# A change to a kernel

A Trainium2 kernel in raw Bass. Each change is traced through the code before it is run; then its result is given, and at the end why.

## The inputs

From the reference program:

~~~python
kernel_name = 'mk_adaln_ffn_d2_seqx_r4_870a35'
~~~

The reference program's inputs, by name, type and shape:

~~~text
x: float32 [4, 512, 512]
fside_BxSxS_0: float32 [4, 512, 512]
cond_512: float32 [4, 128]
L0_cond_w: float32 [512]
L0_cond_u: float32 [512]
L0_ffn_gate_w: float32 [16, 512]
L0_ffn_w1: float32 [16, 352, 512]
L0_ffn_w2: float32 [16, 512, 352]
L0_ffn_w3: float32 [16, 352, 512]
L0_ffn_sw1: float32 [704, 512]
L0_ffn_sw2: float32 [512, 704]
L0_ffn_sw3: float32 [704, 512]
L1_cond_w: float32 [512]
L1_cond_u: float32 [512]
L1_ffn_w1: float32 [2048, 512]
L1_ffn_b1: float32 [2048]
L1_ffn_ln_g: float32 [2048]
L1_ffn_ln_b: float32 [2048]
L1_ffn_w2: float32 [512, 2048]
L1_ffn_b2: float32 [512]
~~~

## The kernel

This version passes the check below. Parts that the changes do not touch are left out, as marked.

~~~python
from contextlib import ExitStack
import concourse.bass as bass
from concourse import mybir
P = 128
# ... lines 5 to 10 stand in the diff
AX_X = mybir.AxisListType.X
B, T, C = 4, 512, 512
CK = C // P
TT = T // P
NT = B * TT
E, TOPK = 16, 2
F = 352
FT = 3
SF = 704
SFT = 6
INNER = 2048
IK = INNER // P
NBLK = (B * T * TOPK + E * (P - 1)) // P
SLOTS = NBLK * P
PIECE = 1024
NPIECE = C * INNER // P // PIECE
# ... lines 27 to 32 stand in the diff
def f32(ap):
    return ap.bitcast(F32)
def build(nc, xT, kT, x, cond, wu, gate, sw13, sw2, w13, w2, wp, b1, lng, lnb, b2, out,
          xslots, yslots, yshared):
    with ExitStack() as ctx:
        base = nc.sbuf_base
        base += -base % 64
        top = [base]
        def region(nbytes):
            at = top[0]
            top[0] += nbytes + (-nbytes % 32)
            return at
# ... lines 45 to 51 stand in the diff
        def place(offset, tensors):
            got = []
            for name, shape, dt in tensors:
                got.append(at(name, shape, dt, offset))
                offset += size(shape, dt) + (-size(shape, dt) % 64)
            return got, offset
        def keep(name, shape, dt):
            return at(name, shape, dt, region(size(shape, dt)))
        ident = keep("ident", [P, P], F32)
# ... lines 61 to 72 left out
        wscale = keep("wscale", [P, 2], F32)
        winv = keep("winv", [P, 2, NPIECE], F32)
        A = region(2 * 4 * (2 * CK * SF + SFT * C))
        Bx = region(2 * 2 * CK * T * 4)
        Ch = region(2 * SFT * T * 4)
        D = region(NT * C * 4)
        W = region(40960)
        Y = region(2 * C * 4)
        assert top[0] <= nc.sbuf_usable_end, (top[0], nc.sbuf_usable_end)
        ratio = at("ratio", [P, B * CK, T], F32, Bx)
        wq = at("wq", [P, NW, PIECE], BF16, W)
        w1q, w2q = wq[:, 0:NPIECE], wq[:, NPIECE:NW]
        y_sb = at("y_sb", [P, 2, C], F32, Y)
        def wait(eng, sem, value):
            if type(value) is not int or value > 0:
                eng.wait_ge(sem, value)
        class Sems:
            def __init__(self, tag):
                self.tag, self.made = tag, {}
            def __getitem__(self, name):
                if name not in self.made:
                    self.made[name] = nc.alloc_semaphore(name=f"{self.tag}_{name}")
                return self.made[name]
        with ExitStack() as st:
# ... lines 97 to 101 left out
            block = st.enter_context(nc.Block())
            @block.sync
            def _(sp):
                sp.dma_start(cond_sb[:], cond).then_inc(s["small_in"], 16)
                sp.dma_start(wu_sb[:], wu).then_inc(s["small_in"], 16)
            @block.gpsimd
            def _(pool):
                pool.memset(ones[:], 1.0).then_inc(s["tables"], 1)
                pool.memset(ident[:], 0.0).then_inc(s["tables"], 1)
                pool.wait_ge(s["tables"], 2)
                pool.affine_select(out=ident[:], in_=ident[:], compare_op=ALU.not_equal, fill=1.0, base=0,
                                   pattern=[[-1, P]], channel_multiplier=1).then_inc(s["tables"], 1)
            @block.tensor
            def _(pe):
                pe.wait_ge(s["small_in"], 32)
                pe.wait_ge(s["tables"], 1)
                pe.matmul(ps_c[:, 0:B], ones[:], cond_sb[:], start=True, stop=True).then_inc(s["cond_sum"], 1)
            @block.scalar
            def _(act):
                act.wait_ge(s["small_in"], 32)
                wv = wu_sb[:].rearrange("p (l k) c -> p l k c", k=2)[:, :, 0, :]
                act.activation(ea[:], wv, ACT.Exp).then_inc(s["exp_w"], 1)
                act.wait_ge(s["exp_w"], 1)
                act.activation(ea[:], ea[:], ACT.Exp, scale=-1.0).then_inc(s["exp_w"], 1)
                act.wait_ge(s["cond_sum"], 1)
                act.activation(tf[:], ps_c[:, 0:B], ACT.Exp, scale=-1.0).then_inc(s["exp_s"], 1)
            @block.vector
            def _(dve):
                dve.wait_ge(s["exp_s"], 1)
                dve.tensor_scalar(tf[:], tf[:], 1.0, None, ALU.add).then_inc(s["tf"], 1)
                dve.wait_ge(s["tf"], 1)
                dve.reciprocal(tf[:], tf[:]).then_inc(s["tf"], 1)
# ... lines 134 to 197 left out
                dve.tensor_tensor(fw[:], fw[:], uv[:, p], ALU.add).then_inc(s["step"], 1)
# ... lines 199 to 211 left out
        with ExitStack() as st:
# ... lines 213 to 249 left out
            ps_t = st.enter_context(nc.psum_tensor("ps_t", [P, TT, P], F32))
            ps_l = st.enter_context(nc.psum_tensor("ps_l", [P, 512], F32))
            ps_u = st.enter_context(nc.psum_tensor("ps_u", [P, 2, 2, T], F32))
            ps_y = st.enter_context(nc.psum_tensor("ps_y", [P, 2, C], F32))
# ... lines 254 to 430 left out
                def step(ins):
                    ins.then_inc(s["route"], 1)
                    done[0] += 1
                    dve.wait_ge(s["route"], done[0])
# ... lines 435 to 440 left out
                    dve.tensor_tensor(probs[:], probs[:], over_experts(top_[:]), ALU.subtract).then_inc(s["centred"], 1)
# ... lines 442 to 574 left out
        with ExitStack() as st:
# ... lines 576 to 599 left out
            ps_h = st.enter_context(nc.psum_tensor("ps_h", [P, 4, P], F32))
            ps_1 = st.enter_context(nc.psum_tensor("ps_1", [P, 512], F32))
            ps_3 = st.enter_context(nc.psum_tensor("ps_3", [P, 512], F32))
            ps_o = st.enter_context(nc.psum_tensor("ps_o", [P, 2, C], F32))
# ... lines 604 to 658 left out
                def store(i, p):
                    sp.wait_ge(s["y_evicted"], i + 1)
                    sp.dma_start(yslots[ds(i * P, P)], y_sb[:, p]).then_inc(s[f"y_out{p}"], 16)
# ... lines 662 to 771 left out
            def _(dve):
# ... lines 773 to 801 left out
                    dve.tensor_tensor_scan(o, d, i_, 0.0, ALU.mult, ALU.add).then_inc(s["step"], 1)
# ... lines 803 to 824 left out
                def late(u, p, part):
# ... lines 826 to 837 left out
                        dve.tensor_tensor(fw[:], fw[:], uv[:], ALU.add).then_inc(s["step"], 1)
                        dve.wait_ge(s["step"], STEPS * u + 6)
                        dve.tensor_scalar(fw[:, 1], fw[:, 1], 1e-8, None, ALU.max).then_inc(s["step"], 1)
                    if part == 2:
                        dve.wait_ge(s["step"], STEPS * u + 7)
                        dve.reciprocal(fw[:, 1], fw[:, 1]).then_inc(s["step"], 1)
# ... lines 844 to 857 left out
                dve.memset(hid[:, F:FT * P], 0.0).then_inc(s["up_done"], 1)
                dve.memset(hid[:, 0:F], 0.0).then_inc(s["down_done"], 1)
# ... lines 860 to 868 left out
            def _(pe):
                def turn_x(i, p):
                    pe.wait_ge(s[f"rows_in{p}"], 8 * (i - p) + 16)
                    if not is_first(i):
                        pe.wait_ge(s["a_lo"], i)
                    for c in range(CK):
                        last = pe.transpose(ps_x[:, c], rows_in[:, p, c * P:(c + 1) * P], ident[:])
                    last.then_inc(s["x_turned"], 1)
                def turn_h(i):
# ... lines 878 to 880 left out
                    for f in range(FT):
                        last = pe.transpose(ps_h[:, f], hid[:, f * P:(f + 1) * P], ident[:])
                    last.then_inc(s["h_turned"], 1)
                def up(i, p, n):
                    pe.wait_ge(s["a_lo"], i + 1)
                    for c in range(CK):
                        pe.wait_ge(*lo_count(n, c))
                        for w, ps in enumerate((ps_1, ps_3)):
                            hi, lo = (buffer(v, n, c)[:, w * F:(w + 1) * F] for v in (wuh, wul))
                            for k, (l_, r_) in enumerate(((ah, hi), (ah, lo), (al, hi))):
                                last = pe.matmul(ps[:, 0:F], l_[:, p, c], r_, start=(c == 0 and k == 0),
                                                 stop=(c == CK - 1 and k == 2))
                    last.then_inc(s["up_done"], 1)
                def down(i, p, n):
                    pe.wait_ge(s["b_lo"], i + 1)
                    pe.wait_ge(s["pool_lo"], NG * n + NG)
                    if type(i) is not int or i >= 2:
                        pe.wait_ge(s["y_evicted"], i - 1)
                    for f in range(FT):
                        r = rows(f)
                        hi, lo = (buffer(v, n, f)[0:r] for v in (wdh, wdl))
                        for k, (l_, r_) in enumerate(((bh, hi), (bh, lo), (bl, hi))):
                            last = pe.matmul(ps_o[:, p], l_[0:r, f], r_, start=(f == 0 and k == 0),
                                             stop=(f == FT - 1 and k == 2))
                    last.then_inc(s["down_done"], 1)
                def turn_of(i):
                    return pe.value_load(turn[0:1, ds(i)], min_val=0, max_val=E - 1)
                def body(i, p, u, part):
# ... lines 909 to 914 left out
                        turn_h(i - 1)
                    up(i, p, n)
                    if not is_first(i):
                        down(i - 1, 1 - p, n_before)
                pe.wait_ge(s["up_done"], 1)
                turn_x(0, 0)
# ... lines 921 to 1283 stand in the diff
        return np.asarray(inputs[name])
    def by_channel(v):
        return v.reshape(B, T, CK, P).transpose(0, 2, 3, 1)
    def column(v):
        return v.reshape(CK, P).T
    def up_weights(w1, w3):
        return np.concatenate([w1, w3], axis=-2).swapaxes(-1, -2).reshape(*w1.shape[:-2], CK, P, -1)
    arrays = {
# ... lines 1292 to 1304 left out
        "b1": a("L1_ffn_b1").reshape(1, INNER),
        "lng": a("L1_ffn_ln_g").reshape(1, INNER),
        "lnb": a("L1_ffn_ln_b").reshape(1, INNER),
        "b2": a("L1_ffn_b2").reshape(1, C),
# ... lines 1309 to 1319 left out
    args.append(nc.dram_tensor("yshared", (NT, P, C), F32, kind="Internal").ap())
# ... lines 1321 to 1323 left out
~~~

## The check

Each version is built for the chip and then run in the instruction-level simulator with its race detector on. The run must end, and the outputs must be finite and agree with the reference within bounds. A version can fail by a data race, a semaphore race, a deadlock, NaN or inf, wrong values, a read of memory that it has not written, or a refusal by the build. The simulator fills memory that was never written with NaN and refuses most reads of bytes that still belong to an earlier tile.

## Change 1, to the kernel above

~~~diff
--- before.py
+++ after.py
@@ -5,6 +5,7 @@
 F32 = mybir.dt.float32
 F32R = mybir.dt.float32r
 BF16 = mybir.dt.bfloat16
+F16 = mybir.dt.float16
 I32 = mybir.dt.int32
 ALU = mybir.AluOpType
 ACT = mybir.ActivationFunctionType
@@ -27,6 +28,8 @@
 NW = 2 * NPIECE
 ROUND = 12582912.0
 EPS = 1e-5
+ROUND16 = 1536.0
+TINY = 1e-5 * EPS ** 0.5
 BR = P
 def ds(i, n=1):
     return bass.ds(i, n)
@@ -45,7 +48,7 @@
         def at(name, shape, dt, offset):
             return nc.alloc_sbuf_tensor_at(name, shape, dt, offset=offset)
         def size(shape, dt):
-            n = 2 if dt == BF16 else 4
+            n = 2 if dt in (BF16, F16) else 4
             for s in shape[1:]:
                 n *= s
             return n
@@ -921,363 +924,319 @@
                 every_block(pe, body)
                 turn_h(NBLK - 1)
                 down(NBLK - 1, (NBLK - 1) % 2, turn_of(NBLK - 1))
-        (x1, z1), end = place(A, [("x1", [P, NT, C], F32), ("z1", [P, NT, C], F32)])
-        assert end <= Bx
-        (alpha, quant1, ssq, amax1, half, minus1, consts, halfalpha, ident_b), _ = place(Y, [
-            ("alpha", [P, NT], F32), ("quant1", [P, NT], F32), ("ssq", [P, NT], F32),
-            ("amax1", [P, NT], F32), ("half", [P, NT], F32), ("minus1", [P, NT], F32),
-            ("consts", [P, 6], F32), ("halfalpha", [P, NT], F32), ("ident_b", [P, P], BF16)])
-        big, end = place(Bx, [
-            ("lng_sb", [P, INNER], F32), ("lnb_sb", [P, INNER], F32), ("b2_sb", [P, C], F32),
-            ("pre", [P, INNER], F32), ("hid5", [P, 2, INNER], F32),
-            ("moved", [P, INNER], F32), ("junk", [P, INNER], BF16), ("hq", [P, INNER], BF16),
-            ("hqT", [P, IK, P], BF16), ("moved1", [P, C], F32), ("xq", [P, C], BF16),
-            ("xqT", [P, 2, CK, P], BF16), ("out_sb", [P, 2, C], F32), ("arow", [BR, 2, P], F32R),
-            ("arows", [BR, NT, P], F32R), ("brow", [BR, INNER], F32R)])
-        lng_sb, lnb_sb, b2_sb, pre, hid5, moved, junk, hq, hqT, moved1, xq, xqT, out_sb, arow, arows, brow = big
-        assert end <= W, (end, W)
         with ExitStack() as st:
-            s = Sems("g")
-            (ya, yb, ysh, xin, sig), end = place(Ch, [
-                ("ya", [P, 2, C], F32), ("yb", [P, 2, C], F32), ("ysh", [P, 2, C], F32),
-                ("xin", [P, 2, C], F32), ("sig", [P, 2, C], F32)])
-            assert end <= D
-            (square, inv, rstd1, ia, ia_hi, winv1, acols), end = place(D, [
-                ("square", [P, C], F32), ("inv", [P, NT], F32), ("rstd1", [P, NT], F32), ("ia", [P, NT], F32),
-                ("ia_hi", [P, NT], F32R), ("winv1", [P, 1], F32), ("acols", [P, NT, BR], F32)])
-            assert end <= Bx + (W - Bx) - 4 * (NT * P + INNER), "free of arows and brow"
-            braw = at("braw", [BR, INNER], F32, W + 32768)
-            ps_r = st.enter_context(nc.psum_tensor("ps_r4", [P, 2, CK, P], F32))
-            ps_a = st.enter_context(nc.psum_tensor("ps_a", [BR, NT, P], F32))
-            PARTS = (slice(0, NT - 4), slice(NT - 4, NT))
+            s = Sems("f")
+            RING, LEAD = 4, 5
+            groups = [(t, t + 2) for t in range(0, NT, 2)]
+            group_of = {t: g for g, v in enumerate(groups) for t in range(*v)}
+            STATS = 6
+            (x1, hid5, pre, lng_sb, hq), end = place(A, [
+                ("x1", [P, NT, C], F32), ("hid5", [P, 2, INNER], F32), ("pre", [P, INNER], F32),
+                ("lng_sb", [P, INNER], F32), ("hq", [P, INNER], F16)])
+            assert end <= Bx
+            (lnb_sb, ya, yb, z1, brow, hqT, junk, sig), end = place(Ch, [
+                ("lnb_sb", [P, INNER], F32), ("ya", [P, RING, C], F32), ("yb", [P, RING, C], F32),
+                ("z1", [P, RING, C], F32), ("brow", [BR, INNER], F32R), ("hqT", [P, IK, P], BF16),
+                ("junk", [P, 2, INNER], BF16), ("sig", [P, 2, C], F32)])
+            assert end <= W
+            (out_sb, xqT, xq, ident_h, wh, half), end = place(W + 32768, [
+                ("out_sb", [P, 2, C], F32), ("xqT", [P, 2, CK, P], BF16), ("xq", [P, C], F16),
+                ("ident_h", [P, P], F16), ("wh", [P, 1], F32), ("half", [P, NT], F32)])
+            assert end <= Y
+            (acols, arow, junk1), end = place(Y, [
+                ("acols", [P, RING, BR], F32R), ("arow", [BR, 2, P], F32R), ("junk1", [P, C], BF16)])
+            assert end <= top[0]
+            names = ("ssq", "ms1", "rstd1", "amax1", "m1", "quant1", "halfalpha", "ia", "gsum", "negmu", "vsum", "msv",
+                     "rstd", "amax2", "m2", "quant2", "hsum", "ms2", "r2", "beta")
+            stats_, end = place(top[0], [(n, [P, NT], F32) for n in names])
+            assert end <= nc.sbuf_usable_end
+            (ssq, ms1, rstd1, amax1, m1, quant1, halfalpha, ia, gsum, negmu, vsum, msv,
+             rstd, amax2, m2, quant2, hsum, ms2, r2, beta) = stats_
+            braw = at("braw", [BR, INNER], F32, A + 4 * (NT * C + 2 * INNER))
+            ps_i = st.enter_context(nc.psum_tensor("ps_i", [P, INNER], F32))
+            ps_k = st.enter_context(nc.psum_tensor("ps_k", [P, IK // 2, P], F16))
+            ps_z = st.enter_context(nc.psum_tensor("ps_z", [P, C], F32))
+            ps_r = st.enter_context(nc.psum_tensor("ps_rt", [P, CK, P], F32))
+            ps_m = st.enter_context(nc.psum_tensor("ps_m", [P, 512], F32))
+            ps_a = ps_m[:, 0:P]
+            ps_q = ps_m[:, 2 * P:4 * P].bitcast(F16).rearrange("p (c n) -> p c n", c=CK)
             block = st.enter_context(nc.Block())
+            FIRST, LAST = -LEAD - 2, NT + 1
+            def there(t):
+                return 0 <= t < NT
+            def nth(t):
+                return t // RING + 1
+            def col(v, t):
+                return v[:, t:t + 1]
+            def steps(step):
+                for t in range(FIRST, LAST + 1):
+                    step(t)
             @block.sync
             def _(sp):
+                def base(t):
+                    if t >= RING:
+                        sp.wait_ge(s["summed"], 2 * (t - RING + 1))
+                    sp.dma_start(x1[:, t], yshared[t]).then_inc(s[f"base_in{t % RING}"], 16)
+                def store(t):
+                    sp.wait_ge(s["out_ready"], t + 1)
+                    sp.dma_start(out[t], out_sb[:, t % 2]).then_inc(s[f"out{t % 2}"], 16)
+                for t in range(RING):
+                    base(t)
+                sp.dma_start(lng_sb[:], lng.to_broadcast([P, INNER])).then_inc(s["rows_in"], 16)
+                sp.dma_start(lnb_sb[:], lnb.to_broadcast([P, INNER])).then_inc(s["rows_in"], 16)
+                sp.wait_ge(s["filled"], 1)
+                for r in (0, 32, 64):
+                    sp.dma_start(braw[r:r + 1], b1).then_inc(s["b_in"], 16)
+                for t in range(RING, NT):
+                    base(t)
                 for t in range(NT):
-                    p = t % 2
-                    if t >= 2:
-                        sp.wait_ge(s[f"x_and_shared{p}"], t // 2)
-                    if t == 4:
-                        sp.wait_ge(s["filled"], 2)
-                        for r in (0, 32, 64):
-                            sp.dma_start(braw[r:r + 1], b1).then_inc(s["b_in"], 16)
-                    sp.dma_start(ysh[:, p], yshared[t]).then_inc(s[f"rows_in{p}"], 16)
-                    sp.dma_start(xin[:, p], x[t]).then_inc(s[f"rows_in{p}"], 16)
+                    store(t)
+                for p in range(2):
+                    sp.wait_ge(s[f"out{p}"], 16 * NT // 2)
             @block.gpsimd
             def _(pool):
-                for t in range(NT):
-                    p = t % 2
-                    if t >= 2:
-                        pool.wait_ge(s["summed"], 2 * (t - 1))
+                def gather(t):
+                    p = t % RING
+                    wait(pool, s["summed"], 2 * (t - RING + 1))
                     for k, dst in enumerate((ya, yb)):
                         pool.indirect_dma_start(dst[:, p], None, yslots, bass.IndirectOffsetOnAxis(
                             ap=slot[:, k, t:t + 1], axis=0)).then_inc(s[f"gathered{p}"], 16)
-                    if p == 0:
-                        pool.wait_ge(s["rows_in0"], 32 * (t // 2 + 1))
-                        pool.tensor_tensor(x1[:, t], xin[:, 0], ysh[:, 0], ALU.add).then_inc(s["x_and_shared0"], 1)
-                    if t == 1:
+                    pool.wait_ge(s[f"base_in{p}"], 16 * nth(t))
+                    pool.dma_start(x1[:, t], x[t], accum_op=ALU.add).then_inc(s[f"gathered{p}"], 16)
+                def add_b2(t):
+                    pool.wait_ge(s["sigx"], t + 1)
+                    wait(pool, s["out_ready"], t - 1)
+                    pool.dma_start(x1[:, t], b2.to_broadcast([P, C]), accum_op=ALU.add).then_inc(s[f"b2_added{t % 2}"], 16)
+                def step(t):
+                    if there(t - 1):
+                        pool.wait_ge(s["sq"], 2 * t)
+                        pool.tensor_tensor(col(r2, t - 1), col(ms2, t - 1), half[:, 0:1], ALU.pow).then_inc(s["r2"], 1)
+                    if there(t):
+                        pool.wait_ge(s["mid"], 4 * t + 4)
+                        pool.tensor_tensor(col(rstd, t), col(msv, t), half[:, 0:1], ALU.pow).then_inc(s["rstd"], 1)
+                    if there(t + LEAD + 2):
+                        gather(t + LEAD + 2)
+                    if t == FIRST:
+                        pool.memset(braw[:], 0.0).then_inc(s["filled"], 1)
+                        pool.memset(f32(acols[:]), 0.0).then_inc(s["filled"], 1)
                         pool.memset(half[:], -0.5).then_inc(s["filled"], 1)
-                        pool.memset(braw[:], 0.0).then_inc(s["filled"], 1)
-                    if t == 2:
-                        pool.memset(acols[:], 0.0).then_inc(s["filled"], 1)
-                    if t == 3:
-                        pool.tensor_copy(ident_b[:], ident[:]).then_inc(s["filled"], 1)
-                pool.wait_ge(s["filled"], 1)
-                for n, v in enumerate(PARTS):
-                    pool.wait_ge(s["mean_square"], n + 1)
-                    pool.tensor_tensor(rstd1[:, v], ssq[:, v], half[:, v], ALU.pow).then_inc(s["rstd"], 1)
-            @block.tensor
-            def _(pe):
-                for t in range(NT):
-                    wait(pe, s["mixed"], t - 1)
-                    for c in range(CK):
-                        last = pe.transpose(ps_r[:, t % 2, c], ratio[:, CK * (t // TT) + c, (t % TT) * P:(t % TT + 1) * P], ident[:])
-                    last.then_inc(s["ratio_turned"], 1)
-                for n, v in enumerate(PARTS):
-                    pe.wait_ge(s["acols"], 3 * n + 3)
-                    for t in range(v.start, v.stop):
-                        last = pe.transpose(ps_a[:, t], acols[:, t], ident[:])
-                    last.then_inc(s["a_turned"], 1)
+                    if t == FIRST + 1:
+                        pool.tensor_copy(ident_h[:], ident[:]).then_inc(s["filled"], 1)
+                        pool.wait_ge(s["filled"], 4)
+                    g = t + LEAD - 1
+                    if there(g) and g % 2:
+                        v = slice(*groups[group_of[g]])
+                        pool.wait_ge(s["ms1"], group_of[g] + 1)
+                        pool.tensor_tensor(rstd1[:, v], ms1[:, v], half[:, v], ALU.pow).then_inc(s["rstd1"], 1)
+                    if there(t):
+                        add_b2(t)
+                steps(step)
             @block.scalar
             def _(act):
-                for t in range(NT):
-                    p = t % 2
-                    act.wait_ge(s["summed"], 2 * t + 2)
-                    wait(act, s["mixed"], t - 1)
-                    act.activation(sig[:, p], x1[:, t], ACT.Sigmoid).then_inc(s["sigmoid"], 1)
-                    if t == 8:
+                def turned_half(t, h):
+                    act.wait_ge(s["h_turned"], 2 * t + h + 1)
+                    wait(act, s["down_done"], t)
+                    n = IK // 2
+                    act.activation(hqT[:, h * n:(h + 1) * n], ps_k[:], ACT.Copy, bias=-ROUND16).then_inc(s["hqT"], 1)
+                def step(t):
+                    if t == FIRST + 1:
                         act.wait_ge(s["b_in"], 48)
-                        act.activation(brow[:], braw[:], ACT.Copy).then_inc(s["brow"], 1)
-                    if t:
-                        act.wait_ge(s["mixed"], t)
-                        wait(act, s["squared"], t - 1)
-                        act.activation(square[:], z1[:, t - 1], ACT.Square, accum_out=ssq[:, t - 1:t]).then_inc(s["squared"], 1)
-                act.wait_ge(s["mixed"], NT)
-                act.wait_ge(s["squared"], NT - 1)
-                act.activation(square[:], z1[:, NT - 1], ACT.Square, accum_out=ssq[:, NT - 1:NT]).then_inc(s["squared"], 1)
-                for n, v in enumerate(PARTS):
-                    act.wait_ge(s["a_turned"], n + 1)
-                    act.activation(arows[:, v], ps_a[:, v], ACT.Copy).then_inc(s["arows"], 1)
+                        act.activation(brow[:], braw[:], ACT.Copy, scale=0.5).then_inc(s["brow"], 1)
+                    if there(t):
+                        p = t % 2
+                        act.wait_ge(s["up_done"], t + 1)
+                        wait(act, s["hq"], t - 1)
+                        wait(act, s["sq"], 2 * t - 3)
+                        act.activation(hid5[:, p], ps_i[:], ACT.Tanh, scale=col(halfalpha, t)).then_inc(s["tanh"], 1)
+                    if there(t - 1):
+                        act.wait_ge(s["normed"], t)
+                        act.activation(junk[:, 1], hid5[:, (t - 1) % 2], ACT.Square, accum_out=col(hsum, t - 1)).then_inc(s["sq"], 1)
+                        act.wait_ge(s["sq"], 2 * t - 1)
+                        act.activation(col(ms2, t - 1), col(hsum, t - 1), ACT.Copy, bias=EPS, scale=1.0 / INNER).then_inc(s["sq"], 1)
+                    if there(t):
+                        act.wait_ge(s["silu2"], t + 1)
+                        act.activation(hid5[:, p], pre[:], ACT.Gelu, scale=col(halfalpha, t), accum_out=col(gsum, t)).then_inc(s["mid"], 1)
+                        act.wait_ge(s["mid"], 4 * t + 1)
+                        act.activation(col(negmu, t), col(gsum, t), ACT.Copy, scale=-1.0 / INNER).then_inc(s["mid"], 1)
+                        act.wait_ge(s["mid"], 4 * t + 2)
+                        act.activation(junk[:, 0], hid5[:, p], ACT.Square, bias=col(negmu, t), accum_out=col(vsum, t)).then_inc(s["mid"], 1)
+                        act.wait_ge(s["mid"], 4 * t + 3)
+                        act.activation(col(msv, t), col(vsum, t), ACT.Copy, bias=EPS, scale=1.0 / INNER).then_inc(s["mid"], 1)
+                    if there(t - 1):
+                        turned_half(t - 1, 0)
+                    g = t + LEAD - 1
+                    if there(g):
+                        act.wait_ge(s["z1"], 2 * g + 1)
+                        wait(act, s["sq1"], g)
+                        act.activation(junk1[:], z1[:, g % RING], ACT.Square, scale=0.5, accum_out=col(ssq, g)).then_inc(s["sq1"], 1)
+                        if g % 2:
+                            v = slice(*groups[group_of[g]])
+                            act.wait_ge(s["sq1"], g + 1)
+                            act.activation(ms1[:, v], ssq[:, v], ACT.Copy, bias=EPS, scale=1.0 / C).then_inc(s["ms1"], 1)
+                    if there(t + 2):
+                        act.wait_ge(s["stat"], STATS * group_of[t + 2] + 2)
+                        wait(act, s["x_turned"], t + 2)
+                        act.activation(xq[:], z1[:, (t + 2) % RING], ACT.Copy, bias=ROUND16, scale=col(quant1, t + 2)).then_inc(s["xq"], 1)
+                    if there(t + LEAD):
+                        act.wait_ge(s["summed"], 2 * (t + LEAD) + 2)
+                        wait(act, s["z1"], 2 * (t + LEAD) - 3)
+                        act.activation(sig[:, (t + LEAD) % 2], x1[:, t + LEAD], ACT.Tanh, scale=0.5).then_inc(s["sigx"], 1)
+                    if there(t - 1):
+                        turned_half(t - 1, 1)
+                    if there(t + 2):
+                        act.wait_ge(s["x_turned"], t + 3)
+                        wait(act, s["up_done"], t + 1)
+                        act.activation(xqT[:, t % 2], ps_q, ACT.Copy, bias=-ROUND16).then_inc(s["xqT"], 1)
+                        act.activation(arow[:, t % 2], ps_a, ACT.Copy).then_inc(s["xqT"], 1)
+                steps(step)
             @block.vector
             def _(dve):
-                def mix(t):
-                    dve.wait_ge(s["sigmoid"], t + 1)
-                    dve.wait_ge(s["ratio_turned"], t + 1)
-                    dve.tensor_tensor(z1[:, t], sig[:, t % 2], ps_r[:, t % 2].rearrange("p c n -> p (c n)"), ALU.mult).then_inc(s["mixed"], 1)
-                    dve.wait_ge(s["mixed"], t + 1)
-                    dve.tensor_reduce(amax1[:, t:t + 1], z1[:, t], AX_X, ALU.max, apply_absolute_value=True).then_inc(s["amax"], 1)
-                def mean_square(n):
-                    v = PARTS[n]
-                    dve.wait_ge(s["squared"], v.stop)
-                    dve.tensor_scalar(ssq[:, v], ssq[:, v], 1.0 / C, EPS, ALU.mult, ALU.add).then_inc(s["mean_square"], 1)
-                def stats(n):
-                    v = PARTS[n]
-                    dve.wait_ge(s["rstd"], n + 1)
-                    dve.wait_ge(s["amax"], v.stop)
-                    dve.tensor_tensor(amax1[:, v], amax1[:, v], rstd1[:, v], ALU.mult).then_inc(s["stat"], 1)
-                    dve.wait_ge(s["stat"], 6 * n + 1)
-                    dve.tensor_scalar(amax1[:, v], amax1[:, v], 1e-5, None, ALU.max).then_inc(s["stat"], 1)
-                    dve.wait_ge(s["stat"], 6 * n + 2)
-                    dve.reciprocal(inv[:, v], amax1[:, v]).then_inc(s["stat"], 1)
-                    dve.tensor_scalar(alpha[:, v], amax1[:, v], wscale[:, 0:1], 1.0 / 127.0, ALU.mult, ALU.mult).then_inc(s["stat"], 1)
-                    if n == 0:
-                        dve.reciprocal(winv1[:], wscale[:, 0:1]).then_inc(s["winv1"], 1)
-                        dve.wait_ge(s["winv1"], 1)
-                    dve.wait_ge(s["stat"], 6 * n + 3)
-                    dve.tensor_scalar(ia[:, v], inv[:, v], winv1[:], 127.0, ALU.mult, ALU.mult).then_inc(s["ia"], 1)
-                    dve.wait_ge(s["ia"], 2 * n + 1)
-                    dve.tensor_copy(ia_hi[:, v], ia[:, v]).then_inc(s["ia"], 1)
-                    dve.wait_ge(s["ia"], 2 * n + 2)
-                    dve.wait_ge(s["filled"], 3)
-                    dve.tensor_copy(acols[:, v, 0], f32(ia_hi[:, v])).then_inc(s["acols"], 1)
-                    dve.tensor_tensor(acols[:, v, 32], ia[:, v], f32(ia_hi[:, v]), ALU.subtract).then_inc(s["acols"], 1)
-                    dve.tensor_copy(acols[:, v, 64], f32(ia_hi[:, v])).then_inc(s["acols"], 1)
-                    dve.wait_ge(s["stat"], 6 * n + 4)
-                    dve.tensor_scalar(halfalpha[:, v], alpha[:, v], 0.5, None, ALU.mult).then_inc(s["stat"], 1)
-                    dve.scalar_tensor_tensor(out=quant1[:, v], in0=inv[:, v], scalar=127.0, in1=rstd1[:, v],
-                                             op0=ALU.mult, op1=ALU.mult).then_inc(s["stat"], 1)
-                for t in range(NT):
-                    p = t % 2
-                    if p:
-                        dve.wait_ge(s["rows_in1"], 32 * (t // 2 + 1))
-                        dve.tensor_tensor(x1[:, t], xin[:, 1], ysh[:, 1], ALU.add).then_inc(s["x_and_shared1"], 1)
-                    dve.wait_ge(s[f"x_and_shared{p}"], t // 2 + 1)
-                    dve.wait_ge(s[f"gathered{p}"], 32 * (t // 2 + 1))
+                def combine(t):
+                    p = t % RING
+                    dve.wait_ge(s[f"gathered{p}"], 48 * nth(t))
                     for k, rows_ in enumerate((ya, yb)):
                         wait(dve, s["summed"], 2 * t + k)
                         dve.scalar_tensor_tensor(out=x1[:, t], in0=rows_[:, p], scalar=weight[:, k, t:t + 1], in1=x1[:, t],
                                                  op0=ALU.mult, op1=ALU.add).then_inc(s["summed"], 1)
-                    if t:
-                        mix(t - 1)
-                    if t == NT - 2:
-                        mean_square(0)
-                    if t == NT - 4:
+                def mix(t):
+                    dve.wait_ge(s["sigx"], t + 1)
+                    dve.wait_ge(s["ratio_turned"], t + 1)
+                    wait(dve, s["xq"], t - RING + 1)
+                    wait(dve, s["sq1"], t - RING + 1)
+                    dve.scalar_tensor_tensor(out=z1[:, t % RING], in0=sig[:, t % 2], scalar=1.0,
+                                             in1=ps_r[:].rearrange("p c n -> p (c n)"),
+                                             op0=ALU.add, op1=ALU.mult).then_inc(s["z1"], 1)
+                    dve.wait_ge(s["z1"], 2 * t + 1)
+                    dve.tensor_reduce(col(amax1, t), z1[:, t % RING], AX_X, ALU.max, apply_absolute_value=True).then_inc(s["z1"], 1)
+                def stats(g):
+                    a, b = groups[g]
+                    v, q = slice(a, b), slice(a % RING, a % RING + b - a)
+                    dve.wait_ge(s["z1"], 2 * b)
+                    dve.tensor_scalar(m1[:, v], amax1[:, v], 1.0 / 127.0, 2.0 * TINY / 127.0, ALU.mult, ALU.max).then_inc(s["stat"], 1)
+                    dve.wait_ge(s["stat"], STATS * g + 1)
+                    dve.reciprocal(quant1[:, v], m1[:, v]).then_inc(s["stat"], 1)
+                    dve.wait_ge(s["rstd1"], g + 1)
+                    if g == 0:
+                        dve.wait_ge(s["wh"], 1)
+                    dve.scalar_tensor_tensor(out=halfalpha[:, v], in0=m1[:, v], scalar=wh[:, 0:1], in1=rstd1[:, v],
+                                             op0=ALU.mult, op1=ALU.mult).then_inc(s["stat"], 1)
+                    dve.wait_ge(s["stat"], STATS * g + 3)
+                    dve.reciprocal(ia[:, v], halfalpha[:, v]).then_inc(s["stat"], 1)
+                    dve.wait_ge(s["stat"], STATS * g + 4)
+                    wait(dve, s["x_turned"], b - RING)
+                    if g == 0:
+                        dve.wait_ge(s["filled"], 4)
+                    dve.tensor_copy(acols[:, q, 0:65:64], ia[:, v].unsqueeze(2).to_broadcast([P, b - a, 2])).then_inc(s["stat"], 1)
+                    dve.wait_ge(s["stat"], STATS * g + 5)
+                    dve.tensor_tensor(f32(acols[:, q, 32]), ia[:, v], f32(acols[:, q, 0]), ALU.subtract).then_inc(s["stat"], 1)
+                def step(t):
+                    p = t % 2
+                    if t == FIRST:
+                        dve.tensor_scalar(wh[:], wscale[:, 0:1], 0.25, None, ALU.mult).then_inc(s["wh"], 1)
+                    if t == FIRST + 2:
                         dve.wait_ge(s["brow"], 1)
-                        dve.tensor_tensor(brow[64:65], braw[64:65], f32(brow[64:65]), ALU.subtract).then_inc(s["brow_lo"], 1)
-                mix(NT - 1)
-                mean_square(1)
-                stats(0)
-                stats(1)
-        with ExitStack() as st:
-            s = Sems("f")
-            (gsum, negmu, vsum, rstd, hsum, r2, amax2, m2, inv2, quant2, beta, factor), end = place(W + 32768, [
-                (n, [P, 2], F32) for n in ("gsum", "negmu", "vsum", "rstd", "hsum", "r2", "amax2", "m2", "inv2",
-                                            "quant2", "beta", "factor")])
-            ps_q = st.enter_context(nc.psum_tensor("ps_q", [P, CK, P], BF16))
-            ps_i = st.enter_context(nc.psum_tensor("ps_i", [P, INNER], F32))
-            ps_k = st.enter_context(nc.psum_tensor("ps_k", [P, 2, IK // 2, P], BF16))
-            ps_z = st.enter_context(nc.psum_tensor("ps_z", [P, C], F32))
-            block = st.enter_context(nc.Block())
-            FIRST, LAST = -2, NT + 2
-            def there(t):
-                return type(t) is not int or 0 <= t < NT
-            def every_step(eng, step):
-                for t in range(FIRST, 4):
-                    step(t, t % 2)
-                with eng.Fori(2, NT // 2 - 1) as j:
-                    step(2 * j, 0)
-                    step(2 * j + 1, 1)
-                for t in range(NT - 2, LAST + 1):
-                    step(t, t % 2)
-            @block.sync
-            def _(sp):
-                for dst, src, n in ((lng_sb, lng, INNER), (lnb_sb, lnb, INNER), (b2_sb, b2, C)):
-                    sp.dma_start(dst[:], src.to_broadcast([P, n])).then_inc(s["rows_in"], 16)
-                def store(t, p):
-                    sp.wait_ge(s["out_ready"], t + 1)
-                    sp.dma_start(out[ds(t)].rearrange("a p n -> p (a n)"), out_sb[:, p]).then_inc(s[f"out{p}"], 16)
-                with sp.Fori(0, NT // 2) as j:
-                    store(2 * j, 0)
-                    store(2 * j + 1, 1)
-                for p in range(2):
-                    sp.wait_ge(s[f"out{p}"], 16 * NT // 2)
-            @block.gpsimd
-            def _(pool):
-                def tiny(out_, a, b, op, name):
-                    pool.tensor_tensor(out_, a, b, op).then_inc(s[name], 1)
-                def const(n):
-                    return consts[:, n:n + 1]
-                def after_square(t, p):
-                    def col(v):
-                        return v[:, p:p + 1]
-                    pool.wait_ge(s["hsq"], t + 1)
-                    tiny(col(hsum), col(hsum), const(1), ALU.mult, "tiny_h")
-                    pool.wait_ge(s["tiny_h"], 3 * t + 1)
-                    tiny(col(hsum), col(hsum), const(2), ALU.add, "tiny_h")
-                    pool.wait_ge(s["tiny_h"], 3 * t + 2)
-                    tiny(col(r2), col(hsum), half[:, 0:1], ALU.pow, "r2")
-                    pool.wait_ge(s["peak"], t + 1)
-                    tiny(col(inv2), col(m2), minus1[:, 0:1], ALU.pow, "tiny_h")
-                    wait(pool, s["out_ready"], t - 1)
-                    tiny(col(beta), col(m2), const(3), ALU.mult, "beta")
-                    pool.wait_ge(s["tiny_h"], 3 * t + 3)
-                    tiny(col(inv2), col(inv2), const(4), ALU.mult, "inv2")
-                    pool.wait_ge(s["inv2"], t + 1)
-                    tiny(col(quant2), col(r2), col(inv2), ALU.mult, "quant2")
-                def after_variance(t, p):
-                    def col(v):
-                        return v[:, p:p + 1]
-                    pool.wait_ge(s["var"], t + 1)
-                    tiny(col(vsum), col(vsum), const(1), ALU.mult, "tiny_v")
-                    pool.wait_ge(s["tiny_v"], 2 * t + 1)
-                    tiny(col(vsum), col(vsum), const(2), ALU.add, "tiny_v")
-                    pool.wait_ge(s["tiny_v"], 2 * t + 2)
-                    tiny(col(rstd), col(vsum), half[:, 0:1], ALU.pow, "rstd")
-                def step(t, p):
-                    if there(t - 1):
-                        after_square(t - 1, 1 - p)
-                    if there(t):
-                        if type(t) is int and t == 0:
-                            pool.wait_ge(s["rows_in"], 48)
-                        x_ = x1[:, ds(t)].rearrange("p a n -> p (a n)")
-                        pool.tensor_tensor(x_, x_, b2_sb[:], ALU.add).then_inc(s["x_bias"], 1)
-                        after_variance(t, p)
-                pool.memset(minus1[:], -1.0).then_inc(s["consts"], 1)
-                for n, value in ((1, 1.0 / INNER), (2, EPS), (4, 127.0)):
-                    pool.memset(const(n), value).then_inc(s["consts"], 1)
-                pool.tensor_scalar(const(3), wscale[:, 1:2], 1.0 / 127.0, None, ALU.mult).then_inc(s["consts"], 1)
-                pool.wait_ge(s["consts"], 5)
-                every_step(pool, step)
-            @block.scalar
-            def _(act):
-                def step(t, p):
-                    if there(t):
-                        act.wait_ge(s["up_done"], t + 1)
-                        wait(act, s["moved"], t - 1)
-                        act.wait_ge(s["factor"], t + 1)
-                        act.activation(hid5[:, p], ps_i[:], ACT.Tanh, scale=factor[:, p:p + 1]).then_inc(s["tanh"], 1)
-                    if there(t - 2):
-                        act.wait_ge(s["h_turned"], t - 1)
-                        wait(act, s["down_done"], t - 2)
-                        act.activation(hqT[:], ps_k[:].rearrange("p a k n -> p (a k) n"), ACT.Copy).then_inc(s["hqT"], 1)
-                    if there(t - 1):
-                        act.wait_ge(s["normed"], t)
-                        act.wait_ge(s["var"], t)
-                        act.activation(junk[:], hid5[:, 1 - p], ACT.Square, accum_out=hsum[:, 1 - p:2 - p]).then_inc(s["hsq"], 1)
-                    if there(t):
-                        act.wait_ge(s["silu2"], t + 1)
-                        act.activation(hid5[:, p], pre[:], ACT.Gelu, scale=factor[:, p:p + 1], accum_out=gsum[:, p:p + 1]).then_inc(s["gelu"], 1)
-                    if there(t):
-                        act.wait_ge(s["gelu"], t + 1)
-                        act.activation(negmu[:, p:p + 1], gsum[:, p:p + 1], ACT.Copy, scale=-1.0 / INNER).then_inc(s["negmu"], 1)
-                        act.wait_ge(s["negmu"], t + 1)
-                        wait(act, s["hsq"], t)
-                        act.activation(junk[:], hid5[:, p], ACT.Square, bias=negmu[:, p:p + 1], accum_out=vsum[:, p:p + 1]).then_inc(s["var"], 1)
-                    if there(t + 1):
-                        act.activation(factor[:, 1 - p:2 - p], halfalpha[:, ds(t + 1)], ACT.Copy).then_inc(s["factor"], 1)
-                    if there(t - 1):
-                        act.wait_ge(s["quant2"], t)
-                        wait(act, s["hq"], t - 1)
-                        act.activation(moved[:], hid5[:, 1 - p], ACT.Copy, bias=ROUND, scale=quant2[:, 1 - p:2 - p]).then_inc(s["moved"], 1)
-                    if there(t + 2):
-                        wait(act, s["xq"], t + 2)
-                        act.activation(moved1[:], z1[:, ds(t + 2)].rearrange("p a n -> p (a n)"), ACT.Copy, bias=ROUND,
-                                       scale=quant1[:, ds(t + 2)]).then_inc(s["moved1"], 1)
-                        act.activation(arow[:, p], f32(arows[:, ds(t + 2)].rearrange("r a n -> r (a n)")), ACT.Copy).then_inc(s["arow"], 1)
-                every_step(act, step)
-            @block.vector
-            def _(dve):
-                def step(t, p):
-                    if there(t - 1):
-                        dve.wait_ge(s["rstd"], t)
-                        dve.wait_ge(s["centred"], t)
-                        dve.scalar_tensor_tensor(out=hid5[:, 1 - p], in0=hid5[:, 1 - p], scalar=rstd[:, 1 - p:2 - p], in1=lnb_sb[:],
-                                                 op0=ALU.mult, op1=ALU.add).then_inc(s["normed"], 1)
+                        dve.scalar_tensor_tensor(out=brow[64:65], in0=braw[64:65], scalar=0.5, in1=f32(brow[64:65]),
+                                                 op0=ALU.mult, op1=ALU.subtract).then_inc(s["brow_lo"], 1)
                     if there(t):
                         dve.wait_ge(s["tanh"], t + 1)
-                        wait(dve, s["gelu"], t)
+                        wait(dve, s["normed"], t)
+                        wait(dve, s["mid"], 4 * t - 3)
                         dve.scalar_tensor_tensor(out=pre[:], in0=hid5[:, p], scalar=1.0, in1=ps_i[:],
                                                  op0=ALU.add, op1=ALU.mult).then_inc(s["silu2"], 1)
-                    if there(t + 1):
-                        dve.wait_ge(s["x_turned"], t + 2)
-                        wait(dve, s["up_done"], t)
-                        dve.tensor_copy(xqT[:, 1 - p], ps_q[:]).then_inc(s["xqT"], 1)
-                    if there(t - 1):
-                        dve.wait_ge(s["normed"], t)
-                        dve.tensor_reduce(amax2[:, 1 - p:2 - p], hid5[:, 1 - p], AX_X, ALU.max, apply_absolute_value=True).then_inc(s["amax"], 1)
-                    if there(t - 3):
-                        q = 1 - p
-                        wait(dve, s[f"out{q}"], 8 * (t - 3 - q))
-                        dve.wait_ge(s["beta"], t - 2)
-                        dve.wait_ge(s["x_bias"], t - 2)
-                        dve.wait_ge(s["down_done"], t - 2)
-                        dve.scalar_tensor_tensor(out=out_sb[:, q], in0=ps_z[:], scalar=beta[:, q:q + 1],
-                                                 in1=x1[:, ds(t - 3)].rearrange("p a n -> p (a n)"),
+                    if there(t + LEAD - 1):
+                        mix(t + LEAD - 1)
+                    if there(t - 2):
+                        o = t - 2
+                        dve.wait_ge(s["down_done"], o + 1)
+                        dve.wait_ge(s["beta"], o + 1)
+                        dve.wait_ge(s[f"b2_added{p}"], 16 * (o // 2 + 1))
+                        wait(dve, s[f"out{p}"], 16 * (o // 2))
+                        dve.scalar_tensor_tensor(out=out_sb[:, p], in0=ps_z[:], scalar=col(beta, o), in1=x1[:, o],
                                                  op0=ALU.mult, op1=ALU.add).then_inc(s["out_ready"], 1)
+                    if there(t):
+                        if t == 0:
+                            dve.wait_ge(s["rows_in"], 32)
+                        dve.wait_ge(s["mid"], 4 * t + 2)
+                        dve.scalar_tensor_tensor(out=pre[:], in0=hid5[:, p], scalar=col(negmu, t), in1=lng_sb[:],
+                                                 op0=ALU.add, op1=ALU.mult).then_inc(s["centred"], 1)
+                    if there(t + LEAD):
+                        combine(t + LEAD)
                     if there(t - 1):
                         dve.wait_ge(s["r2"], t)
-                        dve.wait_ge(s["amax"], t)
-                        dve.tensor_scalar(m2[:, 1 - p:2 - p], amax2[:, 1 - p:2 - p], r2[:, 1 - p:2 - p], 1e-5,
-                                          ALU.mult, ALU.max).then_inc(s["peak"], 1)
+                        dve.tensor_scalar(col(beta, t - 1), col(m2, t - 1), col(r2, t - 1), wscale[:, 1:2],
+                                          ALU.mult, ALU.mult).then_inc(s["beta"], 1)
                     if there(t):
-                        if type(t) is int and t == 0:
-                            dve.wait_ge(s["rows_in"], 48)
-                        dve.wait_ge(s["var"], t + 1)
-                        dve.scalar_tensor_tensor(out=hid5[:, p], in0=hid5[:, p], scalar=negmu[:, p:p + 1], in1=lng_sb[:],
-                                                 op0=ALU.add, op1=ALU.mult).then_inc(s["centred"], 1)
-                    if there(t - 1):
-                        dve.wait_ge(s["moved"], t)
-                        wait(dve, s["h_turned"], t - 1)
-                        dve.tensor_scalar(hq[:], moved[:], ROUND, None, ALU.subtract).then_inc(s["hq"], 1)
-                    if there(t + 2):
-                        dve.wait_ge(s["moved1"], t + 3)
-                        wait(dve, s["x_turned"], t + 2)
-                        dve.tensor_scalar(xq[:], moved1[:], ROUND, None, ALU.subtract).then_inc(s["xq"], 1)
-                every_step(dve, step)
+                        dve.wait_ge(s["centred"], t + 1)
+                        dve.wait_ge(s["rstd"], t + 1)
+                        dve.scalar_tensor_tensor(out=hid5[:, p], in0=pre[:], scalar=col(rstd, t), in1=lnb_sb[:],
+                                                 op0=ALU.mult, op1=ALU.add).then_inc(s["normed"], 1)
+                        dve.wait_ge(s["normed"], t + 1)
+                        dve.tensor_reduce(col(amax2, t), hid5[:, p], AX_X, ALU.max, apply_absolute_value=True).then_inc(s["tail"], 1)
+                        dve.wait_ge(s["tail"], 3 * t + 1)
+                        dve.tensor_scalar(col(m2, t), col(amax2, t), 1.0 / 127.0, TINY / 127.0, ALU.mult, ALU.max).then_inc(s["tail"], 1)
+                        dve.wait_ge(s["tail"], 3 * t + 2)
+                        dve.reciprocal(col(quant2, t), col(m2, t)).then_inc(s["tail"], 1)
+                        dve.wait_ge(s["tail"], 3 * t + 3)
+                        wait(dve, s["h_turned"], 2 * t)
+                        dve.tensor_scalar(hq[:], hid5[:, p], col(quant2, t), ROUND16, ALU.mult, ALU.add).then_inc(s["hq"], 1)
+                    g = t + LEAD - 1
+                    if there(g) and g % 2:
+                        stats(group_of[g])
+                steps(step)
             @block.tensor
             def _(pe):
-                def step(t, p):
+                def up(t):
+                    pe.wait_ge(s["xqT"], 2 * t + 1)
+                    wait(pe, s["silu2"], t)
+                    if t == 0:
+                        pe.wait_ge(s["brow_lo"], 1)
+                    for n in range(INNER // C):
+                        for c in range(CK):
+                            pe.matmul(ps_i[:, n * C:(n + 1) * C], xqT[:, t % 2, c],
+                                      w1q[:, 2 * c + n // 2, (n % 2) * C:(n % 2 + 1) * C], start=c == 0, stop=False)
+                    pe.wait_ge(s["xqT"], 2 * t + 2)
+                    for n in range(INNER // C):
+                        last = pe.matmul(ps_i[:, n * C:(n + 1) * C], arow[:, t % 2], brow[:, n * C:(n + 1) * C],
+                                         start=False, stop=True)
+                    last.then_inc(s["up_done"], 1)
+                def turn_half(t, h):
+                    n = IK // 2
+                    for k in range(n):
+                        last = pe.transpose(ps_k[:, k], hq[:, (h * n + k) * P:(h * n + k + 1) * P], ident_h[:])
+                    last.then_inc(s["h_turned"], 1)
+                def step(t):
+                    if there(t - 1):
+                        pe.wait_ge(s["hq"], t)
+                        wait(pe, s["hqT"], 2 * t - 2)
+                        turn_half(t - 1, 0)
                     if there(t + 1):
-                        pe.wait_ge(s["xqT"], t + 2)
-                        wait(pe, s["silu2"], t + 1)
-                        pe.wait_ge(s["arow"], t + 2)
-                        for n in range(INNER // C):
-                            for c in range(CK):
-                                last = pe.matmul(ps_i[:, n * C:(n + 1) * C], xqT[:, 1 - p, c],
-                                                 w1q[:, 2 * c + n // 2, (n % 2) * C:(n % 2 + 1) * C], start=c == 0, stop=False)
-                            last = pe.matmul(ps_i[:, n * C:(n + 1) * C], arow[:, 1 - p], brow[:, n * C:(n + 1) * C],
-                                             start=False, stop=True)
-                        last.then_inc(s["up_done"], 1)
-                    if there(t - 2):
-                        pe.wait_ge(s["hqT"], t - 1)
-                        wait(pe, s["out_ready"], t - 2)
+                        up(t + 1)
+                    if there(t - 1):
+                        pe.wait_ge(s["hqT"], 2 * t - 1)
+                        turn_half(t - 1, 1)
+                    if there(t + LEAD):
+                        wait(pe, s["z1"], 2 * (t + LEAD) - 1)
+                        for c in range(CK):
+                            u, m = CK * ((t + LEAD) // TT) + c, (t + LEAD) % TT
+                            last = pe.transpose(ps_r[:, c], ratio[:, u, m * P:(m + 1) * P], ident[:])
+                        last.then_inc(s["ratio_turned"], 1)
+                    if there(t + 2):
+                        pe.wait_ge(s["xq"], t + 3)
+                        pe.wait_ge(s["stat"], STATS * (group_of[t + 2] + 1))
+                        wait(pe, s["xqT"], 2 * t + 4)
+                        if t + 2 == 0:
+                            pe.wait_ge(s["filled"], 4)
+                        for c in range(CK):
+                            pe.transpose(ps_q[:, c], xq[:, c * P:(c + 1) * P], ident_h[:])
+                        pe.transpose(ps_a, f32(acols[:, (t + 2) % RING]), ident[:]).then_inc(s["x_turned"], 1)
+                    if there(t - 1):
+                        pe.wait_ge(s["hqT"], 2 * t)
+                        wait(pe, s["out_ready"], t - 1)
                         for k in range(IK):
                             last = pe.matmul(ps_z[:], hqT[:, k], w2q[:, k // 2, (k % 2) * C:(k % 2 + 1) * C],
                                              start=k == 0, stop=k == IK - 1)
                         last.then_inc(s["down_done"], 1)
-                    if there(t - 1):
-                        pe.wait_ge(s["hq"], t)
-                        wait(pe, s["hqT"], t - 1)
-                        for k in range(IK):
-                            last = pe.transpose(ps_k[:, k // 8, k % 8], hq[:, k * P:(k + 1) * P], ident_b[:])
-                        last.then_inc(s["h_turned"], 1)
-                    if there(t + 2):
-                        pe.wait_ge(s["xq"], t + 3)
-                        wait(pe, s["xqT"], t + 2)
-                        for c in range(CK):
-                            last = pe.transpose(ps_q[:, c], xq[:, c * P:(c + 1) * P], ident_b[:])
-                        last.then_inc(s["x_turned"], 1)
-                every_step(pe, step)
+                steps(step)
 def laid_out(inputs):
     import numpy as np
     def a(name):
~~~

### Trace

1. Hunks in order.
   - `F16`, `ROUND16 = 1536.0` and `TINY` are added, and `size` counts F16 as 2 bytes.
   - The last two sections ("g" and "f") become one section "f", a pipeline unrolled over t = -7..17 with LEAD 5 and RING 4.
   - Its SBUF buffers are placed in A, Ch..W, W+32768, Y, and a stats strip at `top[0]`.
   - PSUM becomes `ps_i`, `ps_k`, `ps_z`, `ps_rt`, `ps_m`.
   - Pool DMAs now accumulate `x` and `b2` into `x1`. Quantised values are rounded in F16.

2. SBUF in bytes per partition.
   - A holds 8·(5632+3072) = 69632. New: 32768+16384+8192+8192+4096 = 69632, so `end <= Bx` holds exactly.
   - Ch+D = 24576+32768 = 57344. New: five arrays of 8192 (`lnb_sb`, `ya`, `yb`, `z1`, `brow`), `hqT` 4096, `junk` 8192, `sig` 4096 = 57344, exact.
   - `wq` is 16·1024·2 = 32768. Behind it: 4096+2048+1024+256+64+64 = 7552 of 8192.
   - Y: 2048+1024+1024 = 4096, exact.
   - The stats strip adds 20·64 = 1280 beyond `top[0]`. The printed regions total 204800, but base and the kept tensors of lines 61-72 are omitted, so this total cannot be formed.
   - `ratio` fills Bx (32768) and nothing new lies over it.

3. PSUM: `ps_i` 8192 bytes = 4 banks, and `ps_k` 8·128·2 = 2048, `ps_z`, `ps_rt` and `ps_m` take one each: 8 of 8. In `ps_m`, `ps_a` takes bytes 0-511 and `ps_q` bytes 1024-2047, which is 512 F16 as [4,128]. Do transposes sharing that bank spoil each other? The Trainium skill's PSUM page says the flag clears bits, not data, and 2-byte transposes write aligned pairs at unit step. Nothing accumulates there.

4. Who may touch a bank at once?
   - `ps_m`: PE waits `xqT >= 2t+4` before tile t+2, and two increments per tile make that both ACT copies of tile t+1.
   - `ps_i`: `up(t+1)` waits `silu2 >= t+1`; DVE's silu2 itself waits `tanh`, so ACT and DVE reads are serial.
   - `ps_k`: half 0 of tile t-1 waits `hqT >= 2t-2`, half 1 waits `2t-1`.
   - `ps_z` waits `out_ready`. `ps_r` tile k waits `z1 >= 2k-1`, the first increment of tile k-1, after its product.
   No conflict remains on these five.

5. `braw` lies at A+49152, which is exactly `pre`. Could `pre` overwrite it? Pool memsets it, SP waits `filled` 1 and loads rows 0, 32, 64, ACT copies after `b_in` 48, and DVE builds row 64 after `brow` at t=-5. `pre` is first written by DVE at t=0 after tanh(0), which needs `up(0)`, which waits `brow_lo`. Ordered.

6. x1 accumulation. Base load tile 0 gives `base_in0` 16; Pool waits 16 before `accum_op=ALU.add`, so the two writes are ordered. The two gathers and the accumulate raise `gathered0` to 48, and DVE waits `48 * nth(t)`, the full sum of the three. Tile 4 reuses the semaphore only after `summed >= 2`, and `base(4)` waits the same. `add_b2(t)` waits `sigx >= t+1`, after combine and the last other reader; out waits `b2_added{p} >= 16*(o//2+1)`. Reuse of that parity waits `out_ready >= t-1`, which covers tile t-2. The DMA page's demand for a completion wait before an accumulate on the same bytes is met. Accumulation is issued from GpSimd, and a repeating source is legal.

7. Rings.
   - `z1` slot of t-4: mix waits `xq` and `sq1 >= t-3`, so both ACT readers have ended.
   - `sig`: tile k waits `z1 >= 2k-3`, the product of k-2.
   - `acols`: `x_turned >= b-4`.
   - `xqT`/`arow` for tile t+2 wait `up_done >= t+1`.
   - `hid5` slot of t-2: `hq >= t-1` and `sq >= 2t-3`; the remaining reads come earlier in the chain that leads to `hq`.
   - `hq`: `h_turned >= 2t`. `hqT`: `down_done >= t`. `out_sb`: `16*(o//2)`.
   - `pre` at t: `normed >= t` and `mid >= 4t-3`, gelu of t-1.
   Each count matches its producer.

8. Is the in-place norm safe against ACT's variance square? `normed` waits `rstd >= t+1`, Pool raises it after `mid >= 4t+4`, and that follows the square. The centred value sits in `pre` by then, written after `mid 4t+2`, so gelu no longer reads it.

9. Deadlock, prologue: Pool t=-7 gathers tile 0, waiting only for a base load SP issues at once, then memsets. SP then proceeds past `filled`. Pool t=-3 gathers 4 after combine(0) (DVE t=-5), then waits `ms1` 1 from ACT t=-3, which needs `z1` 3 from mix(1), DVE t=-3; that needs `sigx` 2 from ACT t=-4 and the ratio turn of PE t=-4. DVE's stats(0) closes the same step after Pool's `rstd1`. No cycle.

10. Middle trip t=4.
    - PE: hq(3) half 0 (DVE t=3), up(5) needing silu2(4), half 1 of tile 3, ratio 9, x-turn 6, down(3).
    - ACT: tanh(4), square(3), gelu(4) after silu2(4), half 0, square of z1(8), xq(6), sigx(9), half 1, xqT(6).
    - DVE: silu2(4), mix(8), out(2), centred(4), combine(9), beta(3), normed(4).
    - Pool: r2(3), rstd(4), gather(11), which needs `summed` 16 from combine(7) at DVE t=2; add_b2(4) needs out(2).
    - x-turn 6 needs stats of group 3, done at DVE t=3.
    Every wait points back or to an earlier line of the same step.
    Last trips: t=16 runs tile 15's square, turns and down; t=17 does out(15), and SP finally waits 128 on each parity.

11. Arithmetic.
    - `z1` is 2·sigmoid·ratio; the square has scale 0.5, and `m1` and the clamp are doubled. halfalpha = (2a/127)·(ws/4)·rstd = alpha/2, and ia = 2/alpha meets `brow` halved. Row 64 becomes b/2 minus its rounded part.
    - 1536±127 lies in 1024..2048, where F16 spacing is 1, so the store rounds to integers, exact in BF16 after -1536.
    - beta = (amax2/127)·r2·ws, as before. TINY differs from the old floor only for tiny rows.

12. Operands: 2-byte transposes have F16 input, identity and output. `ident_h` is copied before `filled` 4, which PE awaits. `acols` columns 0 and 64 share one broadcast copy [P,2,2], and column 32 follows `stat` 6g+5. `half` and Pool's `pow` operands are in SBUF. No Pool operand lies in PSUM. Size-changing bitcast and the accumulate keyword rest on the builder.

13. The riskiest new access is the pair of accumulating DMAs into `x1`, closed by `pool.wait_ge(s[f"base_in{p}"], 16 * nth(t))` and `pool.wait_ge(s["sigx"], t + 1)`. The remaining doubt is the 1280-byte strip past `top[0]` and builder acceptance. The forecast is a pass.

Verdict before the run: it passes the check (chance of passing: 79 in 100).

### Result

The version deadlocked.

~~~text
DeadlockException: Deadlock detected!
simulate(): machine quiescent with 7 timeline(s) still parked — deadlock:
  Core 0: DVE waits for SP, SP waits for DVE.
  The program has branches, so an instruction said to be still to come may never run.
  Core 0: DVE is stuck at I-12148 (TensorScalarPtr, kernel.py:1154): f_out0 (Sem206) is 0 and must be >= 16. SP I-11026 (DMACopy, kernel.py:982) would add 16, but comes 3 instructions after I-11020, where SP is stuck; 7 more instructions would add to it.
  Core 0: SP is stuck at I-11020 (DMACopy, kernel.py:979): f_summed (Sem204) is 18 and must be >= 20. DVE I-12153 (TensorScalarPtr, kernel.py:1099) would add 1, but comes 3 instructions after I-12148, where DVE is stuck; 13 more instructions would add to it.
  Core 0: ACT is stuck at I-11529 (EventSemaphore, just before kernel.py:1083): f_summed (Sem204) is 18 and must be >= 20. DVE I-12153 (TensorScalarPtr, kernel.py:1099) would add 1, but comes 3 instructions after I-12148, where DVE is stuck; 13 more instructions would add to it.
  Core 0: PE is stuck at I-12962 (EventSemaphore, just before kernel.py:1236): f_hqT (Sem235) is 7 and must be >= 8. ACT I-11533 (Activation, kernel.py:1040) would add 1, but comes 3 instructions after I-11529, where ACT is stuck; 24 more instructions would add to it.
  Core 0: PL is stuck at I-11208 (DMACopy, kernel.py:1009): f_out_ready (Sem205) is 2 and must be >= 3. DVE I-12148 (TensorScalarPtr, kernel.py:1154) would add 1, but DVE is stuck at it; 13 more instructions would add to it.
~~~

## Trying a fix

SP issues every `base(t)` before its first `store(t)`. Its stuck DMA waits for `summed` 20, and `2 * (t - RING + 1)` is 20 at t = 13: `base(13)`, which needs combine(9). `base(14)` and `base(15)` follow, then `store(0)`, three instructions on, as the message counts. `summed` 18 means that combine(8) was the last. DVE reaches combine(9) in step 4, but first writes tile 2 of `out_sb` there, and its wait on `out0` for 16 needs `store(0)`. That is the cycle. ACT (`summed` 20), PE (`hqT` 8) and Pool (`out_ready` 3) only queue behind it. The loop `for t in range(RING, NT):` placed before all stores set it off. SP must issue in DVE's order: `store(t - 11)` before `base(t)`, since step t - 9 writes output t - 11 and then combines tile t - 4. Dropping either wait would free buffers or semaphores too early.

~~~diff
--- before.py
+++ after.py
@@ -988,7 +988,10 @@
                 for r in (0, 32, 64):
                     sp.dma_start(braw[r:r + 1], b1).then_inc(s["b_in"], 16)
+                behind = RING + LEAD + 2
                 for t in range(RING, NT):
+                    if there(t - behind):
+                        store(t - behind)
                     base(t)
-                for t in range(NT):
+                for t in range(NT - behind, NT):
                     store(t)
                 for p in range(2):
~~~

SP now issues stores 0 to 4 before bases 11 to 15, then stores 5 to 15: each tile once, so the final counts of 128 stand. A store placed before a base adds no later wait, because DVE raises that `out_ready` before the `summed` which the base awaits. Pool's gather(t) follows the same combine. No space or semaphore changes. The remaining risk is a fault in the values or in the tail that the deadlock hid. Chance of passing: 88 in 100.

The patched version passed the check.

The run ended within all bounds, so the check found no second fault behind the deadlock; the patched version was not run on a chip. The patch cures the cycle and gives up no part of the change. The first text's "SP must issue in DVE's order" is too strong: output o waits for `store(o - 2)` in step o + 2, so `store(t - 13)` before `base(t)` already breaks the cycle. No other printed queue needs the same mend.

## Why change 1 failed

The deciding rule comes from the code and the message: a queue held at a wait never reaches its later instructions. The Trainium skill's DMA page says that semaphore waits happen on the issuing sequencer before dispatch, so a chip would hang likewise (not run). Before the change, the loads of `yshared` and `x` stood in section "g", which had no stores. SP's stores in "f" followed only three loads without waits.

The trace in hindsight. Step 10 went wrong, and step 9, true of the prologue, stopped short. Step 9 followed SP only to "SP then proceeds past `filled`". Step 10 listed PE, ACT, DVE and Pool at t=4, never SP's loads and stores there, and concluded "Every wait points back or to an earlier line of the same step". It named DVE's out(2) without that output's wait for a store. Step 7 had matched `out_sb` with `16*(o//2)` by count and did not ask whether the store that raises it could be issued in time.

Listing SP's instructions beside DVE's step 4 would have closed the cycle. Step 13 then ranked the accumulating DMAs as the risk, and those held in the patched version, as did counts such as the 16 that `gather(11)` needs.

To carry over. When a rewrite puts loads and stores on one queue as separate full loops, follow that queue too: check that no load's wait needs compute that itself waits for a store queued behind the load.
